# A change to a kernel

A Trainium2 kernel in raw Bass. Each change is traced through the code before it is run; then its result is given, and at the end why.

## The inputs

The reference program's inputs, by name, type and shape:

~~~text
L0_attn_x: float32 [1, 2048, 256]
L0_attn_W_qkv: float32 [256, 768]
L0_attn_W_o: float32 [256, 256]
L0_ffn_w_gate_up: float32 [2048, 256]
L0_ffn_w_proj: float32 [256, 1024]
L1_attn_Wq: float32 [256, 256]
L1_attn_bq: float32 [256]
L1_attn_Wk: float32 [256, 256]
L1_attn_bk: float32 [256]
L1_attn_Wv: float32 [256, 256]
L1_attn_bv: float32 [256]
L1_attn_Wo: float32 [256, 256]
L1_attn_bo: float32 [256]
L1_ffn_w_gate: float32 [256, 1024]
L1_ffn_w_up: float32 [256, 1024]
L1_ffn_w_down: float32 [1024, 256]
~~~

## The kernel

This version passes the check below. Parts that the changes do not touch are left out, as marked.

~~~python
from collections import namedtuple
from contextlib import ExitStack
import numpy as np
import concourse.bass as bass
from concourse import mybir
F32 = mybir.dt.float32
F32R = mybir.dt.float32r
BF16 = mybir.dt.bfloat16
ALU = mybir.AluOpType
ACT = mybir.ActivationFunctionType
AX = mybir.AxisListType
P = 128
TOK = 2048
D = 256
NT = TOK // P
BLK = 512
NB = TOK // BLK
TPB = BLK // P
KD = D // P
HEADS = 16
HD = D // HEADS
HID = 4 * D
NCH = HID // P
GCH = 4
GROUP = 64
HG = 4
NG = HEADS // HG
VW = 32
NPAIR = HEADS // 2
HALF = P // 2
# ... lines 31 to 34 left out
MROWS = 3
# ... lines 36 to 64 left out
LN_SEMS = "stat aggr var rstd xn tr xhi xlo"
def dve_stats(e, g, s, n, b):
    for j in range(TPB):
        ins = e.bn_stats(g.stats[:, j, :], g.x[:, ds(b * TPB + j, 1), :].rearrange("p a d -> p (a d)"))
# ... lines 69 to 71 left out
    for j in range(TPB):
        ins = e.bn_aggr(g.mv[:, j, :], g.stats[:, j, :])
# ... lines 74 to 76 left out
def dve_normalise(e, g, s, n, b):
    e.wait_ge(s.rstd, n)
    if not (isinstance(n, int) and n == 1):
        e.wait_ge(s.tr, n - 1)
    for j in range(TPB):
        ins = e.tensor_scalar(g.xn[:, j, :], g.x[:, ds(b * TPB + j, 1), :].rearrange("p a d -> p (a d)"),
                              g.mv[:, j, 0:1], g.rstd[:, j:j + 1], ALU.subtract, ALU.mult)
    ins.then_inc(s.xn, 1)
# ... lines 85 to 87 left out
def pe_transpose(e, g, s, n, bank):
    e.wait_ge(s.xn, n)
    for k in range(KD):
        for j in range(TPB):
            ins = e.transpose(g.ps[:, bank + k, j * P:(j + 1) * P], g.xn[:, j, k * P:(k + 1) * P], g.ident[:, :])
    ins.then_inc(s.tr, 1)
def act_hi(e, g, s, n, bank, xh=None):
# ... lines 95 to 97 left out
def dve_lo(e, g, s, n, bank, xh=None, xl=None):
# ... lines 99 to 102 left out
def setup_phase(nc, g, a):
    NW = KD * 2 * HID + NCH * D
    C = 512
    with ExitStack() as ctx:
        s = named(g, nc, "set", "cst xin x0 w0 w1 w2 wb ab sums sc big sgn mag wh df done misc")
        raw = ctx.enter_context(nc.sbuf_tensor("set_raw", [P, NW], F32))
# ... lines 109 to 117 left out
        ln = named(g, nc, "set_ln", LN_SEMS)
# ... lines 119 to 198 left out
def ffn_phase(nc, g, name, ternary, out=None, ahead=(), split=None):
# ... lines 200 to 207 left out
    with ExitStack() as ctx:
        s = named(g, nc, name, names)
        def sb(n, shape, dt):
            return ctx.enter_context(nc.sbuf_tensor(f"{name}_{n}", shape, dt))
# ... lines 212 to 245 left out
        def _(e):
            def gate_up(b, c):
# ... lines 248 to 252 left out
                for half in range(2):
                    col = half * HID + c * P
                    for k in range(KD):
                        if c == 0 and half == 0 and not is_first(b):
                            e.wait_ge(s.xlo, b * KD - KD + k + 1)
                        for q, (w, x) in enumerate(terms):
                            ins = e.matmul(g.ps[:, slots[c] + half, :], w_up[w][:, k, col:col + P], xp[x][:, k, :],
                                           start=k == 0 and q == 0, stop=k == KD - 1 and q == len(terms) - 1)
                ins.then_inc(s.gu, 1)
            def down(b, u, tiles=range(TPB)):
# ... lines 263 to 265 left out
                for j in tiles:
                    todo = [(i, w, x) for i in range(GCH) for w, x in terms]
                    for q, (i, w, x) in enumerate(todo):
                        ins = e.matmul(g.ps[:, 6 + j // 2, (j % 2) * D:(j % 2 + 1) * D], hp[x][:, u, i, j * P:(j + 1) * P],
# ... lines 270 to 273 left out
            def down_by_pair(b, u):
                e.wait_ge(s.mul, b * NCH + NCH)
                for i in range(GCH):
                    if i % 2 == 0:
                        e.wait_ge(s.hlo, (b * 2 + u) * PAIR + i // 2 + 1)
                    for j in range(TPB):
                        for q, (w, x) in enumerate(terms):
                            ins = e.matmul(g.ps[:, down_bank(b) + j // 2, (j % 2) * D:(j % 2 + 1) * D],
# ... lines 282 to 285 left out
            def squares(b, last):
                e.wait_ge(s.sqc, b * NCH + NCH)
                e.wait_ge(s.mul, last)
                for j in range(TPB):
                    for u in range(2):
                        ins = e.matmul(g.ps[:, TB, j:j + 1], ssq[:, u, j * P:(j + 1) * P], g.one_col[:, :],
# ... lines 292 to 321 left out
        def _(e):
# ... lines 323 to 328 left out
            def hi(b, c):
                if not is_first(b):
                    e.wait_ge(s.dn if c >= GCH else s.dnh, b)
                e.activation(hh[:, c // GCH, c % GCH, :], hs[:, c // GCH, c % GCH, :], ACT.Copy).then_inc(s.hhi, 1)
            def hi_pair(b, u, i):
# ... lines 334 to 336 left out
                e.activation(hh[:, u, 2 * i:2 * i + 2, :], ab[:, u, 2 * i:2 * i + 2, :], ACT.Copy).then_inc(s.hhi, 1)
            def normalise(b):
                e.wait_ge(s.shift, b + 1)
                if b:
                    e.wait_ge(s.tr, b)
                for j in range(TPB):
                    ins = e.activation(g.xn[:, j, :], g.x[:, following(b) * TPB + j, :], ACT.Identity,
                                       bias=shift[:, j:j + 1], scale=g.rstd[:, j:j + 1])
                ins.then_inc(s.xn, 1)
# ... lines 346 to 357 left out
            def body(b):
                for c in range(NCH):
# ... lines 360 to 367 left out
                    if split and not is_first(b):
# ... lines 369 to 373 left out
                        e.activation(hi_part, raw, ACT.Copy).then_inc(s.whi, 1)
# ... lines 375 to 386 left out
        def _(e):
            def multiply(b, c):
# ... lines 389 to 392 left out
                e.tensor_tensor(h32[:, c // GCH, c % GCH, :], sil[:, c % 2, :], g.ps[:, slots[c] + 1, :],
                                ALU.mult).then_inc(s.mul, 1)
            def lo(b, c):
                e.wait_ge(s.hhi, b * NCH + c + 1)
                e.tensor_tensor(hl[:, c // GCH, c % GCH, :], h32[:, c // GCH, c % GCH, :],
                                hh[:, c // GCH, c % GCH, :].bitcast(F32), ALU.subtract).then_inc(s.hlo, 1)
            def choose(b, u, step):
                un = b * 2 + u
                if step == 0:
                    e.wait_ge(s.abs, b * NCH + u * GCH + GCH)
                    if un:
                        e.wait_ge(s.rank, un)
# ... lines 405 to 408 left out
                elif step == 2:
                    e.wait_ge(s.cmp, un + 1)
                    if un:
                        e.wait_ge(s.keep, un * GCH)
                    e.tensor_tensor(rank[:, 0:2, :], win[:, 0:4:3, :], win[:, 1:5:3, :], ALU.add)
                    e.tensor_tensor(rank[:, 2:4, :], win[:, 1:3, :], win[:, 3:5, :], ALU.add).then_inc(s.sum, 1)
                    e.wait_ge(s.sum, un + 1)
                    e.tensor_tensor(rank[:, 0:4:3, :], rank[:, 0:4:3, :], win[:, 2:6:3, :], ALU.add)
                    e.tensor_tensor(rank[:, 1:3, :], rank[:, 1:3, :], win[:, 0:6:5, :], ALU.subtract).then_inc(s.rank, 1)
                else:
                    e.wait_ge(s.rank, un + 1)
                    for m, (bound, op) in enumerate([(1.5, ALU.is_gt), (0.5, ALU.is_gt), (0.5, ALU.is_lt), (1.5, ALU.is_lt)]):
                        e.scalar_tensor_tensor(out=ab[:, u, m, :], in0=rank[:, m, :], scalar=bound, in1=h32[:, u, m, :],
                                               op0=op, op1=ALU.mult).then_inc(s.keep, 1)
            def lo_pair(b, u, i):
                e.wait_ge(s.hhi, (b * 2 + u) * PAIR + i + 1)
                e.tensor_tensor(hl[:, u, 2 * i:2 * i + 2, :], ab[:, u, 2 * i:2 * i + 2, :],
                                hh[:, u, 2 * i:2 * i + 2, :].bitcast(F32), ALU.subtract).then_inc(s.hlo, 1)
            def shifts(b):
# ... lines 428 to 430 left out
                e.tensor_scalar(negmean[:, :], g.mv[:, :, 0], -1.0, None, ALU.mult).then_inc(s.mean, 1)
            def mean_squares(b):
                e.wait_ge(s.sqs, b + 1)
                e.tensor_scalar(ms[:, :], g.ps[:, TB, 0:TPB], 4.0 / HID, 4.0 * RMS_EPS, ALU.mult, ALU.add).then_inc(s.ms, 1)
            def residual(b):
# ... lines 436 to 438 left out
                for j in range(TPB):
                    xt = g.x[:, ds(b * TPB + j, 1), :].rearrange("p a d -> p (a d)")
                    ins = e.scalar_tensor_tensor(out=xt, in0=g.ps[:, down_bank(b) + j // 2, (j % 2) * D:(j % 2 + 1) * D],
                                                 scalar=inv[:, j:j + 1] if ternary else 0.5, in1=xt, op0=ALU.mult, op1=ALU.add)
                ins.then_inc(s.res, 1)
# ... lines 444 to 492 left out
        def _(e):
# ... lines 494 to 504 left out
            def split_low(b, pieces):
                for c in pieces:
                    raw, hi_part, lo_part = weight_piece(b, c)
                    e.wait_ge(s.whi, (b - 1) * NCH + c + 1)
                    e.tensor_tensor(lo_part, raw, hi_part.bitcast(F32), ALU.subtract).then_inc(s.wlo, 1)
# ... lines 510 to 512 left out
            def body(b):
                if feeds(b):
                    pool_rstd(e, g, s, b + 1)
                    if not ternary:
                        e.wait_ge(s.mean, b + 1)
                        e.wait_ge(s.rstd, b + 1)
                        e.tensor_tensor(shift[:, :], negmean[:, :], g.rstd[:, :], ALU.mult).then_inc(s.shift, 1)
# ... lines 520 to 551 left out
def projections(nc, g, name, rope, a, sb, splits, small):
    NS = 6
# ... lines 554 to 564 left out
    own = sb("parts", [P, NS if rope else NS - 4, 2, BLK], F32R)
# ... lines 566 to 573 left out
    cp = [s.cp0, s.cp1, s.cp2, s.cp3, s.cp4, s.cp5]
# ... lines 575 to 580 left out
    def parts(b, m):
# ... lines 582 to 587 left out
    def tensor(e, first_products):
        def body(b):
            for m in range(NM):
# ... lines 591 to 594 left out
                for swapped in range(2 if rope else 1):
                    col = swapped * 3 * D + m * P
                    bank = 2 + 2 * (m % 2) + swapped if rope else 2 + m
                    for k in range(KD):
                        if m == 0 and not swapped and not is_first(b):
                            e.wait_ge(s.xlo, b * KD - KD + k + 1)
                        for q, (w, x) in enumerate(terms):
                            ins = e.matmul(g.ps[:, bank, :], wq[w][:, k, col:col + P], xp[x][b % 2][:, k, :],
                                           start=k == 0 and q == 0, stop=k == KD - 1 and q == len(terms) - 1)
                ins.then_inc(s.qk, 1)
                if is_last(b):
                    first_products(m)
                elif m == 2:
                    pe_transpose(e, g, s, b + 1, 0)
            if not is_first(b):
# ... lines 610 to 621 stand in the diff
                    first_products(NM + j)
        e.wait_ge(s.wlo, first_pieces)
        if rope:
            e.wait_ge(s.brow, 4)
        for b in range(NB):
            body(b)
    def scalar(e):
        def body(b):
            for m in range(NM):
                if rope:
# ... lines 632 to 634 left out
                if b * NM + m >= NS:
                    e.wait_ge(cp[slot(b, m)], stored(b, m) - 16)
                e.activation(parts(b, m)[:, 0, :], z[:, m % 2, :] if rope else g.ps[:, 2 + m, :], ACT.Copy).then_inc(s.p0, 1)
                if m == 2 and not is_last(b):
                    act_hi(e, g, s, b + 1, 0, xh[(b + 1) % 2])
            for v in range(2):
                e.wait_ge(s.v, b * 2 + v + 1)
                e.activation(g.v[:, b * TPB + 2 * v:b * TPB + 2 * v + 2, :, 0:HD],
                             g.ps[:, 6 + v, :].rearrange("p (j h d) -> p j h d", j=2, d=HD), ACT.Copy).then_inc(s.vev, 1)
        for i, c, m in pieces:
            raw, hi, _ = splits[i]
            e.activation(hi[:, c:c + m], raw[:, c:c + m], ACT.Copy).then_inc(s.whi, 1)
# ... lines 647 to 649 left out
    def vector(e, first_maxima):
        def rotate(b, m):
# ... lines 652 to 658 left out
            e.scalar_tensor_tensor(out=z[:, m % 2, :], in0=g.ps[:, slot, :], scalar=g.bqk[:, m:m + 1], in1=cs[:, b % 2, 0, :],
                                   op0=ALU.add, op1=ALU.mult).then_inc(s.za, 1)
            if not (is_first(b) and m < 2):
                e.wait_ge(s.zc, n - 1)
            e.scalar_tensor_tensor(out=zb[:, m % 2, :], in0=g.ps[:, slot + 1, :], scalar=g.bqk[:, NM + m:NM + m + 1],
                                   in1=cs[:, b % 2, 1, :], op0=ALU.add, op1=ALU.mult).then_inc(s.za, 1)
        def remainder(b, m):
            e.wait_ge(s.p0, b * NM + m + 1)
            e.tensor_tensor(parts(b, m)[:, 1, :], z[:, m % 2, :] if rope else g.ps[:, 2 + m, :],
                            parts(b, m)[:, 0, :].bitcast(F32), ALU.subtract).then_inc(s.r1, 1)
# ... lines 669 to 691 left out
        for q, (i, c, m) in enumerate(pieces):
            raw, hi, lo = splits[i]
            e.wait_ge(s.whi, q + 1)
            e.tensor_tensor(lo[:, c:c + m], raw[:, c:c + m], hi[:, c:c + m].bitcast(F32), ALU.subtract).then_inc(s.wlo, 1)
        dve_stats(e, g, s, 1, 1)
        if rope:
            one = g.one_col[0:HALF // 2 + 1, :]
            e.tensor_copy(g.one_row[:, :], one.broadcast_to([HALF // 2 + 1, P]))
            e.tensor_scalar(g.brow[:, :], one.broadcast_to([HALF // 2 + 1, 2 * D]), 0.0, None, ALU.mult).then_inc(s.brow, 1)
            e.wait_ge(s.sm, 16 * len(small))
            e.wait_ge(s.brow, 1)
            e.tensor_copy(g.brow[0:1, :], brow_raw[0:1, :]).then_inc(s.brow, 1)
            e.tensor_copy(g.brow[low, :], brow_raw[low, :]).then_inc(s.brow, 1)
            e.wait_ge(s.brow, 3)
            e.tensor_tensor(g.brow[low, :], brow_raw[low, :], g.brow[low, :].bitcast(F32), ALU.subtract).then_inc(s.brow, 1)
# ... lines 707 to 709 left out
    def gpsimd(e):
        e.memset(g.v[:, :, :, HD:HD + 1], 1.0).then_inc(s.vinit, 1)
# ... lines 712 to 719 left out
    def load_k(e, b):
        for c in range(NM // 2, NM):
            e.wait_ge(cp[slot(b, c)], stored(b, c))
        for sec in range(SECS):
            src = a["qk_scratch"][K_PARTS[sec], 1, :, ds(b * BLK, BLK)].rearrange("(h r d) t -> r d h t", r=2, d=HD)
            for r in range(2):
                row = r * HALF + section(sec)
                e.dma_start(g.kt[row:row + HD, :, ds(b * BLK, BLK)].bitcast(F32), src[r]).then_inc(kl[b], 16)
    def sync(e, first_queries):
        def tables(b):
            for t in range(2):
                e.dma_start(cs[:, b % 2, t, :], a["rope"][t, :, ds(b * BLK, BLK)]).then_inc(tab[b % 2], 16)
        for dst, src in small:
            e.dma_start(dst, src).then_inc(s.sm, 16)
# ... lines 734 to 739 left out
        for b in range(NB):
            if rope and b < NB - 1:
                if b:
                    e.wait_ge(s.za, 2 * NM * b)
                else:
                    e.wait_ge(s.brow, 4)
                tables(b + 1)
            for m in range(NM):
                e.wait_ge(s.r1, b * NM + m + 1)
                dst = a["qk_scratch"][:, m // 2, m % 2 * P:(m % 2 + 1) * P, b * BLK:(b + 1) * BLK]
                e.dma_start(dst.rearrange("a p t -> p a t"), parts(b, m).bitcast(F32)).then_inc(cp[slot(b, m)], 16)
# ... lines 751 to 757 left out
    def queries_stored(e, b):
        for m in range(NM // 2):
            e.wait_ge(cp[slot(b, m)], stored(b, m))
    def parts_stored(e):
        for n in range(NM * NB - NS, NM * NB):
            e.wait_ge(cp[slot(n // NM, n % NM)], stored(n // NM, n % NM))
    def keys_loaded(e, b):
        if b == 0:
            e.wait_ge(s.vtab, 32)
        e.wait_ge(kl[b], 16 * 2 * SECS)
    def pairs_read(e):
        if rope:
            e.wait_ge(s.za, 2 * NM * NB)
        else:
            e.wait_ge(s.r1, NM * NB)
    def values_read(e):
        e.wait_ge(s.vev, 2 * NB)
        e.wait_ge(s.vinit, 1)
# ... lines 776 to 782 stand in the diff
        ln = named(g, nc, f"{name}_ln", LN_SEMS)
        def sb(n, shape, dt, c=ctx):
            return c.enter_context(nc.sbuf_tensor(f"{name}_{n}", shape, dt))
        qt = sb("qt", [P, NPAIR, BLK], F32R)
        g.v = sb("v", [P, NT, HEADS, HD + 1], F32)
        mp = sb("maxima", [P, 2, HG, TPB, NB], F32)
        cneg = sb("cneg", [P, HG, TPB], F32)
        crem = sb("crem", [P, HG, TPB], F32)
        crow = sb("crow", [P, TPB, MROWS * HG], BF16)
        ctt = sb("ct", [MROWS * HG, BLK], F32R)
# ... lines 793 to 796 left out
        osb = sb("o", [P, BLK], F32)
        rinv = sb("rinv", [P, TPB, HG], F32)
        pr = sb("probs", [P, PB, HG, BLK], F32)
        SB, OB = 3, 7
        WC, WN = 1024, 6
        wraw = sb("w_raw", [P, KD * 2 * HID + NCH * D], F32) if loads else None
        kflat = g.kt[:, :, :].rearrange("p a t -> p (a t)")
        QLOAD = (2 * SECS + 2) * 16
        STEPS = [(qb, hg) for qb in range(NB) for hg in range(NG)]
        NS = len(STEPS)
        first = [0]
        mbase = [0]
        for qb, _ in STEPS:
            first.append(first[-1] + TPB * (qb + 1))
            mbase.append(mbase[-1] + HG // 2 * TPB * (qb + 1))
        UNITS = first[-1]
        LAG, LEAD = 3, 4
        AHEAD = (0, 0, 1, 1, 1, 1, 2, 2)
# ... lines 815 to 822 stand in the diff
        def score_bank(i):
            if i < 4 * TAIL:
# ... lines 825 to 830 stand in the diff
        def where(unit):
            st = max(i for i in range(NS) if first[i] <= unit)
            return st, unit - first[st]
        def maxima_place(st):
            return max(0, 2 * (first[st] - LEAD))
        def row_place(st):
            return maxima_place(st) + 2
        def out_place(st):
            return 2 * first[st + 1] + LAG + 1
        def due(p):
            for st in range(NS):
# ... lines 842 to 845 left out
            return mbase[NS]
        def max_item(k):
            st = max(i for i in range(NS) if mbase[i] <= k)
            qb = STEPS[st][0]
# ... lines 850 to 854 left out
        def key_tile(st, u):
            qb = STEPS[st][0]
# ... lines 857 to 866 left out
        def _(e):
            free = [None, None]
            ring = 0
            read = 0
# ... lines 871 to 882 left out
            def max_products(k, bank=None):
                nonlocal read
                st, qb, p, t, c, w = max_item(k)
                hg = STEPS[st][1]
                if k == mbase[st]:
                    if qb == 0:
                        e.wait_ge((s.ql, s.qnext, s.qrest, s.qrest)[hg], QLOAD)
                    else:
                        e.wait_ge(s.ql, QLOAD * (NG * (qb - 1) + hg + 2))
# ... lines 892 to 894 left out
                if own:
                    bank = open_slot()
                elif k:
                    e.wait_ge(s.mx, k)
                pair = hg * HG // 2 + p
                for x in range(2):
                    half = slice(x * HALF, (x + 1) * HALF)
# ... lines 902 to 904 left out
                for x in range(2):
                    e.matmul(g.ps[:, bank + x, 0:w], qt[rows_of(x), pair, t * P:(t + 1) * P],
                             g.kt[rows_of(x), pair, c * BLK:c * BLK + w], start=c < qb, stop=True,
                             skip_group_check=c == qb).then_inc(s.amm, 1)
# ... lines 909 to 914 left out
            def scores(un, half):
# ... lines 916 to 918 left out
                if u == 0 and half == 0:
                    e.wait_ge(s.cdma, 32 * (st + 1))
                for x in range(2):
                    i = 4 * un + 2 * half + x
                    rows = slice(x * HALF, (x + 1) * HALF)
                    if i >= 4 * TAIL:
                        e.wait_ge(s.ex, i - SB)
                    elif i >= SB:
                        e.wait_ge(s.ex, i - SB + 1)
                    elif i < 2:
                        e.wait_ge(s.mx, mbase[1])
                    for c in range(2 if u < TPB else 0):
                        e.matmul(g.ps[:, score_bank(i), off:off + P], g.tri[rows, c * P:(c + 1) * P],
                                 g.tri[rows, (2 + c) * P:(3 + c) * P], start=c == 0, stop=False, skip_group_check=True)
                    e.matmul(g.ps[:, score_bank(i), off:BLK], g.kt[rows_of(x), hp, kt * P:(kt + 1) * P],
                             qt[rows_of(x), hp, off:BLK], start=u >= TPB, stop=True,
                             skip_group_check=u < TPB).then_inc(s.st, 1)
            def values(un, half):
                st, u = where(un)
                kt, off = key_tile(st, u)
                tiles = first[st + 1] - first[st]
                cols = pv_halves(off)[half]
                if half == 0:
                    e.wait_ge(s.ex, 4 * un + 4)
                    if u == 0 and st:
                        e.wait_ge(s.ose, st)
                if cols is None:
                    return
                lo, hi = cols
                for h in range(HG):
# ... lines 949 to 955 stand in the diff
                psb = g.ps[:, open_slot(), :].bitcast(BF16)
                for t in range(TPB):
                    ins = e.transpose(psb[0:MROWS * HG, t * P:(t + 1) * P], crow[:, t, :], g.identb[:, :])
                ins.then_inc(s.ct, 1)
                close_slot(s.ctc, st + 1)
            def output_transposes(st, bank):
                nonlocal read
                e.wait_ge(s.ose, st + 1)
                for t in range(TPB):
                    ins = e.transpose(g.ps[:, bank, t * P:(t + 1) * P], osb[:, t * P:(t + 1) * P], g.ident[:, :])
                ins.then_inc(s.ot, 1)
                read += 1
            def output(st):
                output_transposes(st, open_slot())
                close_slot(s.mx, read)
            released = {}
            def open_shared(item):
                n = SHARED.index(item)
                if n >= 3:
                    e.wait_ge(*released[SHARED[n - 3]])
                elif n == 0:
# ... lines 977 to 1004 stand in the diff
                item = f"O{b}{j // 2}"
                if j == 0:
                    e.wait_ge(s.ylo, KD * b + KD)
                if j % 2 == 0:
                    open_shared(item)
                out_product(b, j, shared_bank(item), range(KD))
                released[item] = (s.xres, 2 * b + j // 2 + 1)
            def normal_turn(k):
                item = f"N{k}"
                e.wait_ge(ln.xn, 1)
                bank = open_shared(item)
                for j in range(TPB):
                    ins = e.transpose(g.ps[:, bank, j * P:(j + 1) * P], g.xn[:, j, k * P:(k + 1) * P], g.ident[:, :])
                ins.then_inc(ln.tr, 1)
                released[item] = (ln.xlo, k + 1)
# ... lines 1020 to 1023 left out
            for k in range(EARLY, due(0)):
                max_products(k)
            for p in range(2 * TAIL):
                scores(p // 2, p % 2)
                for k in range(due(p), due(p + 1)):
                    max_products(k)
                for st in range(1, NS):
                    if p == row_place(st):
                        maxima_rows(st)
                for st in range(NS - 2):
                    if p == out_place(st):
# ... lines 1035 to 1042 stand in the diff
                scores(un, 0)
# ... lines 1044 to 1078 stand in the diff
            read = 0
            def maxima(k, bank=None):
                nonlocal ring, read
                st, qb, p, t, c, w = max_item(k)
                if bank is None:
                    bank = slot_bank(ring)
                    ring += 1
                e.wait_ge(s.amm, 2 * k + 2)
                e.tensor_reduce(mp[:, st % 2, 2 * p:2 * p + 2, t, c], g.ps[:, bank:bank + 2, 0:w], AX.X, ALU.max).then_inc(s.mx, 1)
                read += 1
                if k + 1 == mbase[st + 1]:
                    finish_maxima(st)
            def finish_maxima(st):
                qb = STEPS[st][0]
                e.wait_ge(s.mx, read)
                if st:
                    e.wait_ge(s.cfin, st)
                e.tensor_reduce(cneg[:, :, :].rearrange("p h t -> p (h t)"),
                                mp[:, st % 2, :, :, 0:qb + 1].rearrange("p h t c -> p (h t) c"), AX.X, ALU.max,
                                negate=True).then_inc(s.cm, 1)
            def first_maxima(i):
                for k in ahead(i):
                    maxima(k, 0)
            def normalise(st, bank):
                nonlocal read
# ... lines 1104 to 1115 stand in the diff
            def split_turned(b, k):
# ... lines 1117 to 1129 stand in the diff
                e.tensor_tensor(xt, g.ps[:, bank, :], xt, ALU.add).then_inc(s.xres, 1)
            def split_normal(k):
                bank = shared_bank(f"N{k}")
                e.wait_ge(ln.tr, k + 1)
                e.tensor_copy(g.xh[:, k, :], g.ps[:, bank, :]).then_inc(ln.xhi, 1)
                e.wait_ge(ln.xhi, k + 1)
                e.tensor_tensor(g.xl[:, k, :], g.ps[:, bank, :], g.xh[:, k, :].bitcast(F32), ALU.subtract).then_inc(ln.xlo, 1)
            kv.vector(e, first_maxima)
            for k in range(mbase[1], EARLY):
                maxima(k)
# ... lines 1140 to 1142 left out
            for p in range(2 * TAIL):
                for k in range(due(p), due(p + 1)):
                    maxima(k)
                for st in range(1, NS):
                    if p == row_place(st):
                        ring += 1
                for st in range(NS - 2):
                    if p == out_place(st):
                        normalise(st, slot_bank(ring))
                        ring += 1
            split_turned(0, 0)
            split_turned(0, 1)
            residual(0, 0, shared_bank("O00"))
# ... lines 1156 to 1176 stand in the diff
            e.wait_ge(s.xres, 2 * NB)
        @block.gpsimd
        def _(e):
            kv.gpsimd(e)
            cr = crow[:, :, :].rearrange("p t (r a h) -> p a h r t", r=2, a=MROWS)
            whole, rest = [t[:, :, :].rearrange("p (h r) t -> p h r t", r=2) for t in (cneg, crem)]
            def weight_hi(c):
                e.tensor_copy(kflat[:, c * WC:(c + 1) * WC], wraw[:, c * WC:(c + 1) * WC]).then_inc(s.whi, 1)
            def weight_lo(c):
                e.wait_ge(s.whi, c + 1)
                e.tensor_tensor(kflat[:, (WN + c) * WC:(WN + c + 1) * WC], wraw[:, c * WC:(c + 1) * WC],
                                kflat[:, c * WC:(c + 1) * WC].bitcast(F32), ALU.subtract).then_inc(s.wlo, 1)
            for st in range(NS):
                e.wait_ge(s.cm, st + 1)
                if st:
                    e.wait_ge(s.ct, st)
                e.tensor_copy(cr[:, 0], whole).then_inc(s.cp, 1)
                e.wait_ge(s.cp, 3 * st + 1)
                e.tensor_tensor(rest, whole, cr[:, 0], ALU.subtract).then_inc(s.cp, 1)
                e.wait_ge(s.cp, 3 * st + 2)
                e.tensor_copy(cr[:, 1], rest).then_inc(s.cp, 1)
                e.wait_ge(s.cp, 3 * st + 3)
                e.tensor_tensor(cr[:, 2], rest, cr[:, 1], ALU.subtract).then_inc(s.cfin, 1)
                if loads and st == NS - 2:
                    e.wait_ge(s.wraw, 16 * WN)
                    e.wait_ge(s.st, 4 * first[NS - 3])
                    for c in range(4):
                        weight_hi(c)
                    e.wait_ge(s.st, 4 * first[NS - 2])
# ... lines 1206 to 1209 left out
                if loads and st == NS - 1:
                    e.wait_ge(s.st, 4 * first[NS - 1])
# ... lines 1212 to 1215 left out
        def _(e):
            kv.scalar(e)
            ring = EARLY - mbase[1]
            def rows(st, bank):
                e.wait_ge(s.ct, st + 1)
                if st:
                    e.wait_ge(s.cdma, 32 * st)
                psb = g.ps[:, bank, :].bitcast(BF16)
                e.activation(ctt[:, :], psb[0:MROWS * HG, 0:BLK], ACT.Copy).then_inc(s.ctc, 1)
            def exps(un, half):
                st, u = where(un)
                off = key_tile(st, u)[1]
                for x in range(2):
# ... lines 1229 to 1231 left out
                    if h == 0 and un >= PB:
                        e.wait_ge(s.pv, un - PB + 1)
                    e.activation(pr[:, un % PB, h, off:BLK], g.ps[:, score_bank(i), off:BLK], ACT.Exp,
                                 scale=HD ** -0.5).then_inc(s.ex, 1)
            def copy_out(st):
                e.wait_ge(s.pv, first[st + 1])
                if st:
                    e.wait_ge(s.ot, st)
                e.activation(osb[:, :], g.ps[:, OB, :], ACT.Copy).then_inc(s.ose, 1)
            rows(0, slot_bank(ring))
            ring = due(0) - mbase[1] + 1
            for p in range(2 * TAIL):
                exps(p // 2, p % 2)
                ring += due(p + 1) - due(p)
                for st in range(1, NS):
                    if p == row_place(st):
                        rows(st, slot_bank(ring))
                        ring += 1
                for st in range(NS - 2):
                    if p == out_place(st):
                        ring += 1
                    if p == 2 * first[st + 1] + LAG - 1:
                        copy_out(st)
            for un in range(TAIL, UNITS):
                exps(un, 0)
# ... lines 1257 to 1266 stand in the diff
                pairs, toks = slice(hg // 2, (hg + n) // 2), slice(qb * BLK, (qb + 1) * BLK)
                for sec in range(SECS):
                    src = a["qk_scratch"][Q_PARTS[sec], 0, hg * HD:(hg + n) * HD, toks].rearrange("(h r d) t -> r d h t", r=2, d=HD)
                    for r in range(2):
                        row = r * HALF + sec * HD + (sec == 2) * (g.bias_rows + MROWS)
                        e.dma_start(qt[row:row + HD, pairs, :].bitcast(F32), src[r]).then_inc(loaded, 16)
                for r in range(2):
                    e.dma_start(qt[r * HALF + XROW:r * HALF + mrow + MROWS, pairs, :].bitcast(F32),
                                qx[:, hg:hg + n, toks].rearrange("x (h r) t -> r x h t", r=2)[r]).then_inc(loaded, 16)
            def rows(st):
                hg = STEPS[st][1]
                e.wait_ge(s.ctc, st + 1)
                for r in range(2):
                    e.dma_start(qt[r * HALF + mrow:r * HALF + mrow + MROWS, hg * HG // 2:(hg + 1) * HG // 2, :].bitcast(F32),
                                ctt[r * MROWS * HG // 2:(r + 1) * MROWS * HG // 2, :].bitcast(F32)).then_inc(s.cdma, 16)
            def first_queries(e, part):
                if part == 0:
                    kv.queries_stored(e, 0)
                    load_q(0, 0, HG, s.ql)
# ... lines 1286 to 1291 left out
            for st in range(NS):
                qb, hg = STEPS[st]
# ... lines 1294 to 1297 left out
                if qb < NB - 1:
                    e.wait_ge(s.st, 4 * first[st + 1])
                    e.wait_ge(s.ql, QLOAD * (st + 1))
                    if st == 1:
                        e.wait_ge(s.qnext, QLOAD)
                    if st == 2:
                        e.wait_ge(s.qrest, QLOAD)
                    kv.queries_stored(e, qb + 1)
                    load_q(qb + 1, hg * HG, HG, s.ql)
                if loads and NG <= st < NG + WN:
# ... lines 1308 to 1310 left out
                    c = st - NG
                    e.dma_start(wraw[:, c * WC:(c + 1) * WC].rearrange("p (k n) -> p k n", k=loads[c][1]),
                                loads[c][0]).then_inc(s.wraw, 16)
            e.wait_ge(s.cdma, 32 * NS)
def build(nc, a, out):
    with ExitStack() as ctx:
        def sb(n, shape, dt, c=ctx):
            return c.enter_context(nc.sbuf_tensor(n, shape, dt))
        g = Shared()
        g.sems = []
        g.ps = ctx.enter_context(nc.psum_tensor("psum", [P, 8, 512], F32))
        g.x = sb("x_resident", [P, NT, D], F32)
        g.xh, g.xl, g.xn = sb("xh", [P, KD, BLK], F32R), sb("xl", [P, KD, BLK], F32R), sb("xn", [P, TPB, D], F32)
        g.cst = sb("consts", [P, 2 * P + BLK], F32)
        g.tri = sb("tri", [P, 4 * P], BF16)
        g.ident = g.cst[:, 0:P]
        g.identb = sb("identb", [P, P], BF16)
# ... lines 1328 to 1334 stand in the diff
        def attention_loads(rope):
            n = KD * (5 if rope else 3) * D
            names = ("w_qkv1", "w_o1") if rope else ("w_qkv", "w_o")
            return [(kmajor(a[names[0]]), (KD, n // KD), raw[:, 0:n]), (kmajor(a[names[1]]), (KD, D), raw[:, n:n + KD * D])]
        def attention(name, rope, c):
            g.bias_rows = 0 if rope else 8
            g.krows = SECS * HD + g.bias_rows + MROWS
            n = KD * (5 if rope else 3) * D
            g.wo_h, g.wo_l = sb(f"{name}_wo_h", [P, KD * D], F32R, c), sb(f"{name}_wo_l", [P, KD * D], F32R, c)
            if rope:
                g.bqk, g.brow = sb("bqk", [P, 8], F32, c), sb("brow", [HALF // 2 + 1, 2 * D], F32R, c)
            with ExitStack() as c2:
                g.kt = sb(f"{name}_kt", [P, NPAIR, TOK], F32R, c if rope else c2)
                attention_phase(nc, g, f"{name}_att", rope, a, a["qx_rope"] if rope else a["qx_alibi"],
                                [raw[:, 0:n], raw[:, n:n + KD * D]],
                                [(g.bqk[:, :], a["b_qk"])] if rope else [], ffn_pieces if rope else [])
        def ffn_weights(c, tag):
            g.wgu_h, g.wgu_l = sb(f"wgu_h{tag}", [P, KD * 2 * HID], F32R, c), sb(f"wgu_l{tag}", [P, KD * 2 * HID], F32R, c)
            g.wdn_h, g.wdn_l = sb(f"wdn_h{tag}", [P, NCH * D], F32R, c), sb(f"wdn_l{tag}", [P, NCH * D], F32R, c)
# ... lines 1354 to 1378 left out
def shape_constants():
    f32 = np.float32
    bf = np.dtype("bfloat16")
    ident = np.eye(P, dtype=f32)
# ... lines 1383 to 1404 left out
    rope = np.stack([np.tile(np.cos(angle).T, (P // HD, 1)), np.tile((np.sin(angle) * sign).T, (P // HD, 1))])
    return {"consts": consts, "tri": tri.astype(bf), "in_kx": kx, "in_qx_alibi": qx,
            "in_qx_rope": np.zeros((MROWS, HEADS, TOK), f32), "rope": rope.astype(f32)}
def kernel(**inputs):
# ... lines 1409 to 1433 left out
    a["qk_scratch"] = nc.dram_tensor("qk_scratch", (2, 2, D, TOK), F32, kind="Internal").ap()
# ... lines 1435 to 1440 left out
~~~

## The check

Each version is built for the chip and then run in the instruction-level simulator with its race detector on. The run must end, and the outputs must be finite and agree with the reference within bounds. A version can fail by a data race, a semaphore race, a deadlock, NaN or inf, wrong values, a read of memory that it has not written, or a refusal by the build. The simulator fills memory that was never written with NaN and refuses most reads of bytes that still belong to an earlier tile. The race detector takes semaphore waits and drains, with what follows from them, as order. Queue order serves between TensorE's matmuls and transposes, except in the row-tile case below; on another engine it does not order a compute instruction's write after an earlier compute instruction's read, whatever the distance. It also counts as data races, when nothing orders them, two engines on one PSUM bank and 32-partition quadrant, reads included; two matmuls from different row tiles of one tiling mode into one bank and quadrant; and two Pool instructions in which different Q7 cores both read or both write the same 16 partitions, the cores being counted from each operand's start partition. A wait on an engine's compute instruction covers its earlier compute instructions. Most reads of SBUF or PSUM bytes last written under another tensor's name are refused, padding included.

## Change 1, to the kernel above

~~~diff
--- before.py
+++ after.py
@@ -610,12 +610,14 @@
                 e.wait_ge(s.vev, 2 * b)
             for j in range(TPB):
                 dst = g.ps[:, 6 + j // 2, (j % 2) * D:(j % 2 + 1) * D]
+                if rope and j % 2 == 0:
+                    e.matmul(g.ps[:, 6 + j // 2, :].rearrange("p (a d) -> p a d", a=2), g.one_row[:, :],
+                             g.brow[:, 0:D].unsqueeze(1).broadcast_to([HALF // 2 + 1, 2, D]),
+                             start=True, stop=False, skip_group_check=True)
                 todo = [(k, w, x) for k in range(KD) for w, x in terms]
                 for q, (k, w, x) in enumerate(todo):
                     ins = e.matmul(dst, xp[x][b % 2][:, k, j * P:(j + 1) * P], wq[w][:, k, 2 * D:3 * D],
-                                   start=q == 0, stop=not rope and q == len(todo) - 1)
-                if rope:
-                    ins = e.matmul(dst, g.one_row[:, :], g.brow[:, 0:D], start=False, stop=True)
+                                   start=q == 0 and not rope, stop=q == len(todo) - 1, skip_group_check=rope)
                 if j % 2:
                     ins.then_inc(s.v, 1)
                 if is_last(b):
@@ -776,7 +778,7 @@
     return Projections(tensor, scalar, vector, gpsimd, sync, load_k, queries_stored, parts_stored, keys_loaded,
                        pairs_read, values_read)
 def attention_phase(nc, g, name, rope, a, qx, splits, small, loads=()):
-    names = "ql qnext qrest amm mx cfin cm cp ct ctc cdma st ex pv ose ot ri yt yhi ylo po xres"
+    names = "ql qnext qrest amm mx cfin cm cp ct ctc cdma st ex pv ose ot ri yt yhi ylo po xres pvl oh oth yl"
     names += " wraw whi wlo" if loads else ""
     with ExitStack() as ctx:
         s = named(g, nc, name, names)
@@ -815,8 +817,9 @@
         EARLY = mbase[1] + 2
         TAIL = first[NS - 1]
         DELAY = 2
-        SHARED = ("T00", "T01", "O00", "T10", "O01", "Y14", "T11", "O10", "T20", "O11", "T21", "N0", "N1",
-                  "O20", "T30", "O21", "T31", "Y15")
+        SHARED = ("T00", "T01", "O00", "T10", "O01", "Y14", "T11", "O10", "T20", "O11", "T21", "O20", "T30", "O21",
+                  "N0", "N1", "Y15", "T31")
+        HALVES = (slice(0, BLK // 2), slice(BLK // 2, BLK))
         wo = [t[:, :].rearrange("p (k n) -> p k n", k=KD) for t in (g.wo_h, g.wo_l)]
         def shared_bank(item):
             return SB + SHARED.index(item) % 3
@@ -825,6 +828,10 @@
                 return i % SB
             n = (i - 4 * TAIL) % (SB + 1)
             return 2 * SB if n == 0 else (4 * TAIL + n - 1) % SB
+        def heads_out(st, tiles):
+            qb, hg = STEPS[st]
+            rows = slice(qb * TPB + tiles[0], qb * TPB + tiles[-1] + 1)
+            return g.y[:, rows, hg * HG * HD:(hg + 1) * HG * HD].rearrange("p t (h d) -> p t h d", h=HG)
         def out_parts(b, k):
             slot = (KD * b + k) % 3
             return qt[:, 2 * slot, :], qt[:, 2 * slot + 1, :]
@@ -949,7 +956,9 @@
                     ins = e.matmul(g.ps[h * VW:h * VW + HD + 1, OB, lo:hi], g.v[:, kt, STEPS[st][1] * HG + h, :],
                                    pr[:, un % PB, h, lo:hi], start=u == 0 and half == 0, stop=u == tiles - 1,
                                    skip_group_check=True)
-                if hi == BLK:
+                if un == UNITS - 1:
+                    ins.then_inc(s.pvl, 1)
+                elif hi == BLK:
                     ins.then_inc(s.pv, 1)
             def maxima_rows(st):
                 e.wait_ge(s.cfin, st + 1)
@@ -977,28 +986,29 @@
                     e.wait_ge(*free[0])
                     e.wait_ge(*free[1])
                 return shared_bank(item)
-            yv = g.y[:, :, :].rearrange("p (b a t) c -> p b a t c", b=NB, a=NG)
-            def turn(b, group, tiles):
-                item = f"T{b}{group // KD}"
-                r = group % (NG // KD) * HG * HD
-                if group % (NG // KD) == 0 and tiles[0] == 0:
-                    open_shared(item)
+            def turn_tiles(b, k, tiles):
                 for j in tiles:
-                    ins = e.matmul(g.ps[r:r + HG * HD, shared_bank(item), j * P:(j + 1) * P], yv[:, b, group, j, :],
-                                   g.ident[:, :], start=True, stop=True)
-                if group % (NG // KD) and tiles[-1] == TPB - 1:
-                    ins.then_inc(s.yt, 1)
-                    released[item] = (s.ylo, KD * b + group // KD + 1)
+                    ins = e.transpose(g.ps[:, shared_bank(f"T{b}{k}"), j * P:(j + 1) * P],
+                                      g.y[:, b * TPB + j, k * P:(k + 1) * P], g.ident[:, :])
+                ins.then_inc(s.yt, 1)
+            def turn(b, k):
+                item = f"T{b}{k}"
+                open_shared(item)
+                turn_tiles(b, k, range(TPB))
+                released[item] = (s.ylo, KD * b + k + 1)
+            def out_bias(bank):
+                e.matmul(g.ps[:, bank, :].rearrange("p (a d) -> p a d", a=2), g.one_row[:, :],
+                         g.brow[:, D:2 * D].unsqueeze(1).broadcast_to([HALF // 2 + 1, 2, D]),
+                         start=True, stop=False, skip_group_check=True)
             def out_product(b, j, bank, parts):
+                if rope and j % 2 == 0 and 0 in parts:
+                    out_bias(bank)
                 for k in parts:
                     yh, yl = out_parts(b, k)
                     for q, (w, y) in enumerate([(0, yh), (0, yl), (1, yh)]):
                         ins = e.matmul(g.ps[:, bank, (j % 2) * D:(j % 2 + 1) * D], y[:, j * P:(j + 1) * P], wo[w][:, k, :],
-                                       start=k == 0 and q == 0 and j % 2 == 0,
-                                       stop=not rope and k == KD - 1 and q == 2, skip_group_check=True)
-                if rope and KD - 1 in parts:
-                    ins = e.matmul(g.ps[:, bank, (j % 2) * D:(j % 2 + 1) * D], g.one_row[:, :], g.brow[:, D:2 * D],
-                                   start=False, stop=True, skip_group_check=True)
+                                       start=not rope and k == 0 and q == 0 and j % 2 == 0,
+                                       stop=k == KD - 1 and q == 2, skip_group_check=True)
                 if j % 2 and KD - 1 in parts:
                     ins.then_inc(s.po, 1)
             def project(b, j):
@@ -1035,8 +1045,8 @@
                         output(st)
                 if p >= LAG:
                     values((p - LAG) // 2, (p - LAG) % 2)
-                if p >= 2 * TAIL - NG:
-                    turn(0, p - 2 * TAIL + NG, range(TPB))
+                if p >= 2 * TAIL - KD:
+                    turn(0, p - 2 * TAIL + KD)
             for un in range(TAIL, UNITS):
                 u = un - TAIL
                 b, q = divmod(u, TPB + 1)
@@ -1044,35 +1054,39 @@
                 scores(un, 1)
                 if 1 <= q and b < NB - 1:
                     project(b, q - 1)
+                if q == 0 and 0 < b < NB - 1:
+                    turn(b, 1)
                 if u:
                     values(un - DELAY, 0)
                 values(un - DELAY, 1)
                 if q == 2:
-                    turn(b + 1, 0, range(TPB))
-                    turn(b + 1, 1, range(TPB))
-                if q == 4 and b < NB - 2:
-                    turn(b + 1, 2, range(TPB))
-                    turn(b + 1, 3, range(TPB))
+                    turn(b + 1, 0)
                 if u == 3:
                     output_transposes(NS - 2, open_shared("Y14"))
                     released["Y14"] = (s.mx, read)
-                if u == 10:
-                    normal_turn(0)
-                    normal_turn(1)
-                if u == 14:
-                    turn(NB - 1, 2, range(TPB))
-            for un in range(UNITS - DELAY, UNITS):
-                values(un, 0)
-                values(un, 1)
+            values(UNITS - DELAY, 0)
+            values(UNITS - DELAY, 1)
+            normal_turn(0)
+            normal_turn(1)
+            values(UNITS - 1, 0)
+            values(UNITS - 1, 1)
             e.wait_ge(s.ylo, KD * NB - 1)
             for j in range(TPB):
                 out_product(NB - 1, j, j // 2, range(1))
-            output_transposes(NS - 1, open_shared("Y15"))
-            e.wait_ge(s.mx, read)
-            turn(NB - 1, 3, range(TPB))
-            e.wait_ge(s.ylo, KD * NB)
-            for j in range(TPB):
-                out_product(NB - 1, j, j // 2, range(1, KD))
+            bank = open_shared("Y15")
+            for half in range(2):
+                e.wait_ge(s.oh, half + 1)
+                for t in range(2 * half, 2 * half + 2):
+                    ins = e.transpose(g.ps[:, bank, t * P:(t + 1) * P], osb[:, t * P:(t + 1) * P], g.ident[:, :])
+                ins.then_inc(s.oth, 1)
+            open_shared("T31")
+            for half in range(2):
+                e.wait_ge(s.yl, half + 1)
+                turn_tiles(NB - 1, 1, range(2 * half, 2 * half + 2))
+            for half in range(2):
+                e.wait_ge(s.ylo, KD * NB + half)
+                for j in range(2 * half, 2 * half + 2):
+                    out_product(NB - 1, j, half, range(1, KD))
         @block.vector
         def _(e):
             ring = 0
@@ -1104,12 +1118,10 @@
                 if st == 0:
                     kv.parts_stored(e)
                 e.wait_ge(s.ot, st + 1)
-                if st == NS - 1:
-                    e.wait_ge(s.mx, read)
                 po = g.ps[:, bank, :].rearrange("p (t h w) -> p t h w", t=TPB, h=HG)
                 e.reciprocal(rinv[:, :, :], po[:, :, :, HD]).then_inc(s.ri, 1)
                 e.wait_ge(s.ri, st + 1)
-                yv = g.y[:, st * TPB:(st + 1) * TPB, :].rearrange("p t (h d) -> p t h d", h=HG)
+                yv = heads_out(st, range(TPB))
                 e.tensor_tensor(yv, po[:, :, :, 0:HD], rinv[:, :, :].unsqueeze(3).broadcast_to([P, TPB, HG, HD]),
                                 ALU.mult).then_inc(s.mx, 1)
                 read += 1
@@ -1117,13 +1129,26 @@
                 n = KD * b + k
                 bank = shared_bank(f"T{b}{k}")
                 hi, lo = out_parts(b, k)
-                if n < KD * NB - 1:
-                    e.wait_ge(s.yt, n + 1)
-                    if n >= 3:
-                        e.wait_ge(s.po, 2 * ((n - 3) // KD) + 2)
-                    e.tensor_copy(hi, g.ps[:, bank, :]).then_inc(s.yhi, 1)
+                e.wait_ge(s.yt, n + 1)
+                if n >= 3:
+                    e.wait_ge(s.po, 2 * ((n - 3) // KD) + 2)
+                e.tensor_copy(hi, g.ps[:, bank, :]).then_inc(s.yhi, 1)
                 e.wait_ge(s.yhi, n + 1)
                 e.tensor_tensor(lo, g.ps[:, bank, :], hi.bitcast(F32), ALU.subtract).then_inc(s.ylo, 1)
+            def last_normalise(half):
+                tiles = slice(2 * half, 2 * half + 2)
+                e.wait_ge(s.oth, half + 1)
+                po = g.ps[:, shared_bank("Y15"), HALVES[half]].rearrange("p (t h w) -> p t h w", t=TPB // 2, h=HG)
+                e.reciprocal(rinv[:, tiles, :], po[:, :, :, HD]).then_inc(s.ri, 1)
+                e.wait_ge(s.ri, NS + half)
+                yv = heads_out(NS - 1, range(2 * half, 2 * half + 2))
+                e.tensor_tensor(yv, po[:, :, :, 0:HD], rinv[:, tiles, :].unsqueeze(3).broadcast_to([P, TPB // 2, HG, HD]),
+                                ALU.mult).then_inc(s.yl, 1)
+            def last_split(half):
+                hi, lo = out_parts(NB - 1, KD - 1)
+                e.wait_ge(s.yhi, KD * NB + half)
+                e.tensor_tensor(lo[:, HALVES[half]], g.ps[:, shared_bank("T31"), HALVES[half]], hi[:, HALVES[half]].bitcast(F32),
+                                ALU.subtract).then_inc(s.ylo, 1)
             def residual(b, half, bank):
                 e.wait_ge(s.po, 2 * b + half + 1)
                 xt = g.x[:, b * TPB + 2 * half:b * TPB + 2 * half + 2, :].rearrange("p a d -> p (a d)")
@@ -1156,21 +1181,23 @@
             split_turned(1, 0)
             normalise(NS - 2, shared_bank("Y14"))
             residual(0, 1, shared_bank("O01"))
+            split_turned(1, 1)
             e.wait_ge(s.xres, 2)
             dve_stats(e, g, ln, 1, 0)
-            split_turned(1, 1)
-            dve_normalise(e, g, ln, 1, 0)
             residual(1, 0, shared_bank("O10"))
             split_turned(2, 0)
             residual(1, 1, shared_bank("O11"))
             split_turned(2, 1)
-            split_normal(0)
-            split_normal(1)
+            dve_normalise(e, g, ln, 1, 0)
             residual(2, 0, shared_bank("O20"))
             split_turned(3, 0)
             residual(2, 1, shared_bank("O21"))
-            normalise(NS - 1, shared_bank("Y15"))
-            split_turned(3, 1)
+            split_normal(0)
+            split_normal(1)
+            for half in range(2):
+                last_normalise(half)
+            for half in range(2):
+                last_split(half)
             residual(3, 0, 0)
             residual(3, 1, 1)
             e.wait_ge(s.mx, read)
@@ -1257,10 +1284,15 @@
                 exps(un, 1)
                 if un == TAIL + 1:
                     copy_out(NS - 2)
-            copy_out(NS - 1)
-            e.wait_ge(s.yt, KD * NB)
+            e.wait_ge(s.ot, NS - 1)
+            for half in range(2):
+                e.wait_ge(s.pvl, half + 1)
+                e.activation(osb[:, HALVES[half]], g.ps[:, OB, HALVES[half]], ACT.Copy).then_inc(s.oh, 1)
             e.wait_ge(s.po, 2 * (NB - 1))
-            e.activation(out_parts(NB - 1, KD - 1)[0], g.ps[:, shared_bank("T31"), :], ACT.Copy).then_inc(s.yhi, 1)
+            for half in range(2):
+                e.wait_ge(s.yt, KD * NB + half)
+                e.activation(out_parts(NB - 1, KD - 1)[0][:, HALVES[half]], g.ps[:, shared_bank("T31"), HALVES[half]],
+                             ACT.Copy).then_inc(s.yhi, 1)
         @block.sync
         def _(e):
             def load_q(qb, hg, n, loaded):
@@ -1328,7 +1360,7 @@
         g.mhalf, g.one_col, g.one_row = sb("mhalf", [P, TPB], F32), sb("one_col", [P, 1], F32), sb("one_row", [HALF // 2 + 1, P], F32R)
         g.stats, g.mv = sb("stats", [P, TPB, 6], F32), sb("mv", [P, TPB, 2], F32)
         g.var, g.rstd, g.fence = sb("var", [P, TPB], F32), sb("rstd", [P, TPB], F32), sb("fence", [P, 4], F32)
-        g.y = sb("y", [P, NB * NG * TPB, HG * HD], F32)
+        g.y = sb("y", [P, NT, D], F32)
         raw = g.y[:, :, :].rearrange("p a c -> p (a c)")
         def kmajor(ap):
             return ap.rearrange("(k p) n -> p k n", p=P)
~~~

### Trace

1. The hunks in order:
 - `projections.tensor`: with rope, a 33-row bias matmul over all 512 columns of bank 6 or 7 comes first with `start=True`; the products follow with no start.
 - `names`: four new semaphores, `pvl oh oth yl`.
 - `SHARED` is reordered; `HALVES` splits 512 columns at 256.
 - `heads_out` addresses the new `g.y` layout.
 - `values`: the last unit increments `pvl` on each half instead of `pv`.
 - `turn`, `turn_tiles`, `out_bias`, `out_product`: whole 128x128 transposes, with the bias first.
 - The PE tail loop is rescheduled. Y15 and T31 are issued in halves.
 - Vector: `normalise`, `split_turned`, `last_normalise`, `last_split`, and their order.
 - Scalar: `osb` and the T31 high part are copied in halves.
 - `g.y` becomes `[P, NT, D]`.

2. V bias. Does the new start clear something still needed? For j=0 the bias writes bank 6, columns 0 to 511, with `start=True`. The products of j=0 and j=1 then add into columns 0-255 and 256-511. The Trainium skill's PSUM page says the clear covers the whole bank in the written quadrants, and all 128 partitions are written, so every bit is set before the products. Bank 7 is the same at j=2. The moving operand is `[33, 2, 256]` with a zero step, 512 columns, and a read may repeat. `e.wait_ge(s.brow, 4)` precedes body(0) and covers the earlier `one_row` copy on Vector. Without rope, `start=q == 0` stays. This closes.

3. Layout. `g.y` was 64 rows of 64 and is now 16 of 256: 4096 elements either way, so `raw` keeps its size. Step 13 has qb=3, hg=1: rows 12-15, columns 64-127. T30 reads columns 0-127 (steps 12 and 13) and T31 reads 128-255 (steps 14 and 15). The output of `normalise` has three free dims (steps 256, 16, 1). Pool's `tensor_tensor(cr[:, 2], ...)` in the passing kernel already uses three unmergeable ones. This closes.

4. Shared banks. With `SB + index % 3`: T00 3, T01 4, O00 5, T10 3, O01 4, Y14 5, T11 3, O10 4, T20 5, O11 3, T21 4, O20 5, T30 3, O21 4, N0 5, N1 3, Y15 4, T31 5. Is each predecessor in `released` when it is opened? The tail has 16 units:
 - u=1 opens O00; u=2 T10 (ylo 1); u=3 O01 (ylo 2), then Y14 (xres 1);
 - u=5 T11 (ylo 3); u=6 O10 (xres 2); u=7 T20 (Y14's mx); u=8 O11 (ylo 4);
 - u=10 T21 (xres 3); u=11 O20 (ylo 5); u=12 T30 (xres 4); u=13 O21 (ylo 6);
 - after the loop N0 (xres 5), N1 (ylo 7), Y15 (xres 6), T31 (ln.xlo 1).
 The PE order equals the tuple order, so every key exists.

5. Is there a cycle with Vector? split(1,0) needs yt 3 from u=2. `normalise(14)` needs ot 15 from u=3, which needs xres 1 from residual(0,0), whose po 1 comes at u=2. residual(0,1) needs po 2 at u=4; split(1,1) needs yt 4 at u=5; residual(1,0) needs po 3 at u=7; split(2,1) needs yt 6 at u=10 and po 4 at u=9. residual(2,1) needs po 6 at u=14, and only then does split_normal wait for N0. No wait points forward, as far as the printed lines show; Pool's `rstd` for `ln` is in omitted lines.

6. Counts. `yt` reaches 7 at T30 and then 8 and 9 by halves; Scalar waits for `KD * NB + half`, that is 8 and 9. `yhi` and `ylo` also reach 8 and 9, and the final PE waits ask for exactly those. `ri` is 15 after step 14, then 16 and 17, against `NS + half`. The counts agree.

7. The last PV unit. PE issues
 `values(UNITS - 1, 0)`
 `values(UNITS - 1, 1)`
 with no wait in the second: its only waits sit under `if half == 0`. Each half writes `g.ps[h * VW:h * VW + HD + 1, OB, lo:hi]`, which is bank 7 in all four quadrants, and increments `pvl`. Scalar does `e.wait_ge(s.pvl, half + 1)` and then reads `g.ps[:, OB, HALVES[half]]`. With pvl at 1, Scalar may read bank 7, columns 0-255, while PE writes bank 7 for half 1.

8. Does anything order those two? Scalar's earlier wait, `s.ot` at NS-1 = 15, was met back at u=3. PE's first wait on this copy is `e.wait_ge(s.oh, half + 1)`, after the half-1 matmuls and the out products. So neither the half-1 matmuls before the read nor the read before them is ordered. Are the columns disjoint enough to save it? The Trainium skill's PSUM page says a collision goes by bank and quadrant, whether or not the bytes overlap, and the check counts it the same way.

9. `pv_halves` is left out. Could its split remove the pair? If both halves of the last unit are present, the pair exists for any split. If one half were `None`, `pvl` would stop at 1 and Scalar's wait for 2 would hang. `key_tile` is also unseen, but `u < TPB` marks the diagonal tiles and u=15 is past them, so a full width cut in two is the natural reading. Neither reading passes.

10. Y15, bank 4. PE transposes tiles 0 and 1 into columns 0-255, sets oth to 1, waits for oh 2 and transposes tiles 2 and 3 into columns 256-511. Vector waits only for oth 1 before `e.reciprocal(rinv[:, tiles, :], po[:, :, :, HD])` on the first half. PE's second half waits for Scalar's `oh`, not for Vector. This is a second unordered pair on one bank, independent of `pv_halves`.

11. T31, bank 5. Half 0 sets yt to 8. Scalar then reads columns 0-255, while PE waits only for yl 2 before writing columns 256-511. Both yl values come from `last_normalise`, which does not wait for Scalar's T31 copy. `last_split(0)` on Vector likewise reads bank 5 after yhi 8 while Scalar may read half 1 after yt 9; reads against reads count too.

12. The final products use bank 0 for half 0 and bank 1 for half 1. `residual(3, 0, 0)` reads bank 0 after po 7 while PE writes bank 1, so those banks differ. Before that, `values(UNITS - 1, 0)` waits for all exps, so banks 0 and 1 are free of scores. This closes.

13. Weighing. The layout, bank rotation and counts hold. Cutting an evacuation in halves inside one PSUM bank leaves PE writing beside a Scalar or Vector read of that bank at OB, Y15 and T31. The missing order holds on every schedule, and the OB pair is met first. A hang would need a one-sided `pv_halves`, which is unlikely. The forecast is a data race in the form of a PSUM bank conflict.

Verdict before the run: it fails with a data race (chance of passing: 4 in 100).

### Result

The version failed with a data race.

~~~text
PsumBankConflict: PSUM bank conflict (core 0): Activation READ(psum) and the earlier PE WRITE(psum) both use PSUM bank 7, partitions 0-31, and nothing orders them: the earlier instruction is PE instruction #4497 and engine Activation is only synchronized with PE instructions through #4496.
Prior Instruction I-6655 :  PE Matmult out=[dt.float32@psum_set+3840:[[4096, 17], [1, 256]]] in=[dt.float32@l0_att_probs_set+256:[[6144, 128], [1, 256]], dt.float32@l0_att_v_set+3196:[[4352, 128], [1, 17]]] start_tensor_calc=False stop_tensor_calc=True tile_size=(128, 32) tile_position=(0, 0) 
Current Instruction I-9403 : ACT Activation wait:S[l0_att_pvl]>=1 out=[dt.float32@l0_att_o_set:[[512, 128], [1, 256]]] in=[dt.float32@psum_set+3584:[[4096, 128], [1, 256]], 0, 1, 0] func=ActivationFunctionType.Copy  update:S[l0_att_oh]++1
~~~

## Trying a fix

Steps 7 and 8 found it: PE #4497 writes bank 7, columns 256-511, while Activation I-9403 holds only `l0_att_pvl` >= 1, covering #4496. The copies need both PV halves; steps 10 and 11's pairs need separate banks, and banks 2 and 6 are free by then.

~~~diff
--- before.py
+++ after.py
@@ -829,4 +829,6 @@
             n = (i - 4 * TAIL) % (SB + 1)
             return 2 * SB if n == 0 else (4 * TAIL + n - 1) % SB
+        def half_bank(item, half):
+            return (shared_bank(item), SB - 1 if item == "T31" else 2 * SB)[half]
         def heads_out(st, tiles):
             qb, hg = STEPS[st]
@@ -987,13 +989,12 @@
                     e.wait_ge(*free[1])
                 return shared_bank(item)
-            def turn_tiles(b, k, tiles):
+            def turn_tiles(b, k, tiles, bank):
                 for j in tiles:
-                    ins = e.transpose(g.ps[:, shared_bank(f"T{b}{k}"), j * P:(j + 1) * P],
+                    ins = e.transpose(g.ps[:, bank, j * P:(j + 1) * P],
                                       g.y[:, b * TPB + j, k * P:(k + 1) * P], g.ident[:, :])
                 ins.then_inc(s.yt, 1)
             def turn(b, k):
                 item = f"T{b}{k}"
-                open_shared(item)
-                turn_tiles(b, k, range(TPB))
+                turn_tiles(b, k, range(TPB), open_shared(item))
                 released[item] = (s.ylo, KD * b + k + 1)
             def out_bias(bank):
@@ -1074,14 +1075,15 @@
             for j in range(TPB):
                 out_product(NB - 1, j, j // 2, range(1))
-            bank = open_shared("Y15")
+            open_shared("Y15")
             for half in range(2):
                 e.wait_ge(s.oh, half + 1)
                 for t in range(2 * half, 2 * half + 2):
-                    ins = e.transpose(g.ps[:, bank, t * P:(t + 1) * P], osb[:, t * P:(t + 1) * P], g.ident[:, :])
+                    ins = e.transpose(g.ps[:, half_bank("Y15", half), t * P:(t + 1) * P], osb[:, t * P:(t + 1) * P],
+                                      g.ident[:, :])
                 ins.then_inc(s.oth, 1)
             open_shared("T31")
             for half in range(2):
                 e.wait_ge(s.yl, half + 1)
-                turn_tiles(NB - 1, 1, range(2 * half, 2 * half + 2))
+                turn_tiles(NB - 1, 1, range(2 * half, 2 * half + 2), half_bank("T31", half))
             for half in range(2):
                 e.wait_ge(s.ylo, KD * NB + half)
@@ -1139,5 +1141,5 @@
                 tiles = slice(2 * half, 2 * half + 2)
                 e.wait_ge(s.oth, half + 1)
-                po = g.ps[:, shared_bank("Y15"), HALVES[half]].rearrange("p (t h w) -> p t h w", t=TPB // 2, h=HG)
+                po = g.ps[:, half_bank("Y15", half), HALVES[half]].rearrange("p (t h w) -> p t h w", t=TPB // 2, h=HG)
                 e.reciprocal(rinv[:, tiles, :], po[:, :, :, HD]).then_inc(s.ri, 1)
                 e.wait_ge(s.ri, NS + half)
@@ -1148,5 +1150,5 @@
                 hi, lo = out_parts(NB - 1, KD - 1)
                 e.wait_ge(s.yhi, KD * NB + half)
-                e.tensor_tensor(lo[:, HALVES[half]], g.ps[:, shared_bank("T31"), HALVES[half]], hi[:, HALVES[half]].bitcast(F32),
+                e.tensor_tensor(lo[:, HALVES[half]], g.ps[:, half_bank("T31", half), HALVES[half]], hi[:, HALVES[half]].bitcast(F32),
                                 ALU.subtract).then_inc(s.ylo, 1)
             def residual(b, half, bank):
@@ -1286,11 +1288,11 @@
                     copy_out(NS - 2)
             e.wait_ge(s.ot, NS - 1)
+            e.wait_ge(s.pvl, 2)
             for half in range(2):
-                e.wait_ge(s.pvl, half + 1)
                 e.activation(osb[:, HALVES[half]], g.ps[:, OB, HALVES[half]], ACT.Copy).then_inc(s.oh, 1)
             e.wait_ge(s.po, 2 * (NB - 1))
             for half in range(2):
                 e.wait_ge(s.yt, KD * NB + half)
-                e.activation(out_parts(NB - 1, KD - 1)[0][:, HALVES[half]], g.ps[:, shared_bank("T31"), HALVES[half]],
+                e.activation(out_parts(NB - 1, KD - 1)[0][:, HALVES[half]], g.ps[:, half_bank("T31", half), HALVES[half]],
                              ACT.Copy).then_inc(s.yhi, 1)
         @block.sync
~~~

Waiting for `pvl` 2 orders both PV writes before either copy of bank 7. Y15 then uses banks 4 and 6, T31 banks 5 and 2, so no half is written or read beside its partner. PE has already waited for every exponential, so reusing 2 and 6 is ordered, and no count changes. The remaining risk is the rope layer or the following phase, which the first message may have hidden; the printed lines show no fault there. Chance of passing: 80 in 100.

The patched version passed the check.

The run confirms that the kernel passes with both PV halves awaited and with Y15 and T31 split over banks 4 and 6, and 5 and 2; it was not run on a chip. The patch cures the fault. It gives up the overlap of the first `osb` copy with the second PV half and keeps the later halves. The Y15 and T31 hunks were not tested alone, so the run does not prove each one needed.

## Why change 1 failed

The rule comes from the check and from the Trainium skill's PSUM page: accesses by two engines are judged by bank and 32-partition quadrant, so disjoint columns give no protection. Before the change, `copy_out(NS - 1)` waited for `s.pv` of every unit, and Y15 and T31 were each filled whole before being read.

On a chip the results could be harmed if the two accesses overlap in time: that page reports that such an overlap raises `PSUM_COLLISION` and that most colliding reads return wrong data.

The trace in hindsight. Steps 7 and 8 decided it. Step 9 rested on the omitted `pv_halves`; the message settles that doubt, since the second half is present and the split is at column 256.

The bank list, `ri` 16 and 17, and `yt` 8 and 9 recount correctly.

The further faults of steps 10 and 11 follow from the printed lines, but no run shows them. The patched version no longer puts both halves of Y15 or T31 in one bank. Step 5 left Pool's `rstd` to omitted lines; the patched version ran to the end, so no deadlock lay there.

To carry over. When a PSUM evacuation is cut in halves so that it overlaps the producer, check that the halves lie in different banks (or quadrants), or that waits order each engine's accesses there against every other engine's, reads against reads included; disjoint columns of one bank are not enough.
